# A change to a kernel

A Trainium2 kernel in raw Bass. Each change is traced through the code before it is run; then its result is given, and at the end why.

## The inputs

The reference program's inputs, by name, type and shape:

~~~text
L0_attn_hidden_states: float32 [8, 256, 256]
L0_attn_in_proj_w: float32 [4640, 256]
L0_attn_z_bias: float32 [256]
L0_attn_conv_w: float32 [4352, 4]
L0_attn_conv_b: float32 [4352]
L0_attn_D: float32 [32]
L0_attn_out_proj_w: float32 [256, 256]
L0_attn_norm1_w: float32 [256]
L0_attn_norm2_w: float32 [256]
L0_attn_gate_w: float32 [1024, 256]
L0_attn_up_w: float32 [1024, 256]
L0_attn_down_w: float32 [256, 1024]
L0_ffn_W: float32 [256, 256]
L0_ffn_gate_w: float32 [8, 256]
L0_ffn_A: float32 [8, 16, 256]
L0_ffn_B: float32 [8, 256, 16]
L1_attn_Wq: float32 [256, 256]
L1_attn_bq: float32 [256]
L1_attn_Wk: float32 [256, 256]
L1_attn_bk: float32 [256]
L1_attn_Wv: float32 [256, 256]
L1_attn_bv: float32 [256]
L1_attn_Wo: float32 [256, 256]
L1_attn_bo: float32 [256]
L1_ffn_router_w: float32 [64, 256]
L1_ffn_router_bias: float32 [64]
L1_ffn_gate_w: float32 [64, 64, 256]
L1_ffn_up_w: float32 [64, 64, 256]
L1_ffn_down_w: float32 [64, 256, 64]
L1_ffn_sh_gate_w: float32 [2, 256, 256]
L1_ffn_sh_up_w: float32 [2, 256, 256]
L1_ffn_sh_down_w: float32 [2, 256, 256]
~~~

## The kernel

This version passes the check below. Parts that the changes do not touch are left out, as marked.

~~~python
from contextlib import ExitStack
import concourse.bass as bass
from concourse import mybir
ALU = mybir.AluOpType
ACT = mybir.ActivationFunctionType
AX = mybir.AxisListType
F32 = mybir.dt.float32
BF16 = mybir.dt.bfloat16
U32 = mybir.dt.uint32
P = 128
D = 256
DC = D // P
SEQ = 256
TOKENS = 8 * SEQ
GROUP = 512
ROUNDS = TOKENS // GROUP
# ... lines 17 to 38 left out
NOWHERE = 4 * TOKENS * TOPK
# ... lines 40 to 59 left out
    def full(self, key, r):
        b, n = self.place[key, r]
        return self.full_sems[b], self.base[b] + n + 1
# ... lines 63 to 74 left out
def sandwich(nc, A, out):
    with ExitStack() as ctx:
# ... lines 77 to 86 left out
        banks = [ctx.enter_context(nc.psum_tensor(f"bank{i}", [P, 512], F32)) for i in (0, 1)]
        both_cb = [ctx.enter_context(nc.psum_tensor(f"bank{i}_{i + 1}", [P, 2, 512], F32)) for i in (2, 4, 6)]
        banks += [pair[:, i, :] for pair in both_cb for i in range(2)]
        full = [sem(f"bank_full{i}") for i in range(8)]
        drained = [sem(f"bank_drained{i}") for i in range(8)]
        xn_dram = nc.dram_tensor("xn_dram", (1 + TOKENS, D), F32, kind="Internal").ap()
        y_dram = nc.dram_tensor("y_dram", (TOKENS * TOPK, D), F32, kind="Internal").ap()
        cum_dram = nc.dram_tensor("cum_dram", (HEADS, SEQS, TRI), F32, kind="Internal").ap()
        x3_dram = nc.dram_tensor("x3_dram", (TOKENS, D), F32, kind="Internal").ap()
        sh_dram = nc.dram_tensor("sh_dram", (TOKENS, D), F32, kind="Internal").ap()
# ... lines 97 to 131 left out
        tmp = sb("tmp", [P, TILES, D])
# ... lines 133 to 208 left out
        before = sb("before", [P, TILES + 1, E1], BF16)
# ... lines 210 to 212 left out
        wts = sb("wts", [P, ROUNDS, TILES * TOPK])
# ... lines 214 to 217 left out
        LAST = ROUNDS - 1
# ... lines 219 to 231 left out
        for r in range(ROUNDS):
# ... lines 233 to 315 left out
        CREDIT = 16
        ZERO_FILL = 16 * (1 + TOKENS * TOPK // GROUP)
# ... lines 318 to 367 left out
        sh_out = sem("sh_out")
# ... lines 369 to 378 left out
            + pieces(v_pad[:, :, :, :, :].rearrange("p t g e d -> p t (g e d)"), EG * D) \
            + pieces(hf[:, 4:6, :], EG * D)
        egu = [ew[3 * (g // 2) + g % 2].rearrange("p (k e j) -> p k e j", k=DC, e=EG) for g in range(EGROUPS)]
        edn = [ew[3 * p + 2].rearrange("p (e d) -> p e d", e=EG) for p in range(EPAIRS)]
        xg = [(xin, hn, xf, x1)[g // 4][:, g % 4, :] for g in range(EGROUPS)]
        xgT = [uT[:, i, :].rearrange("p (g k s) -> p g k s", g=2, k=DC) for i in range(2)]
        small = w_lora[:, :, :].rearrange("p k n -> p (k n)")
        esg = [small[:, i * P:(i + 1) * P].rearrange("p (g f) -> p g f", g=2) for i in range(2)]
        eh = [small[:, (2 + i) * P:(3 + i) * P] for i in range(2)]
        ehT = [small[:, (4 + i) * P:(5 + i) * P] for i in range(2)]
        yt = [u[:, 2 * i:2 * i + 2, :] for i in range(2)] \
            + [uT_moe[:, i, :].rearrange("p (g d) -> p g d", g=2) for i in range(2)]
        yk = [hf[:, 2 * s:2 * s + 2, :].rearrange("p a b -> p (a b)").rearrange("p (k d) -> p k d", k=TOPK)
              for s in range(TILES)]
        shx = [piece.rearrange("p (a d) -> p a d", a=2)
               for home in (dec[:, :, :], turned_p[:, :, :], xc[:, :, :], sz[:, :, :], yg[:, :, :], w_sgu[:, :, :])
               for piece in pieces(home, 2 * D)]
        acc = [xin[:, s, :] for s in range(4)]
        ot = [tmp[:, s, :] for s in range(4)]
        tail = BankPlan(banks, full, drained)
        tail.base = plan.count
        for p in range(EPAIRS):
            tail.use(("XG", p), p % 2)
            tail.use(("GU", p), 2 + p % 2)
            tail.use(("HT", p), 4 + p % 2)
            for g in (2 * p, 2 * p + 1):
                tail.use(("YO", g), 6 + g % 2)
        sums = BankPlan(banks, full, drained)
        sums.base = [n + m for n, m in zip(tail.base, tail.count)]
        for i in range(TOKENS // P):
            sums.use(("SUM", i), i % 4)
        e_in = [sem(f"e_in{p}") for p in range(EPAIRS)]
        xg_in = [sem(f"xg_in{g}") for g in range(EGROUPS)]
        e_silu = signal("e_silu", EPAIRS)
        y_out = [sem(f"y_out{s}") for s in range(4)]
        tidx_ready = sem("tidx_ready")
        yidx_ready = sem("yidx_ready")
        yk_in = [sem(f"yk_in{s}") for s in range(TILES)]
        shx_in = [sem(f"shx_in{q}") for q in range(TOKENS // P // 4)]
        var2 = signal("var2", TOKENS // P)
        rstd2 = signal("rstd2", TOKENS // P)
        out_ready = signal("out_ready", TOKENS // P)
        stored = [sem(f"stored{s}") for s in range(4)]
        chain2 = signal("dve_chain2", 3 * TOKENS // P)
        diag = [h1[:, 2 * i:2 * i + 2, :].rearrange("p t (k q) -> p (t k) q", q=P) for i in range(2)]
        diag_ready = sem("diag_ready")
        def load_experts(sp, p):
            for g in (2 * p, 2 * p + 1):
                sp.dma_start(egu[g], A["w_egu"][:, :, g * EG:(g + 1) * EG, :]).then_inc(e_in[p], 16)
                rows = slice(g % 2 * F1, g % 2 * F1 + F1)
                sp.dma_start(edn[p][rows, :, :], A["w_edn"][:, g * EG:(g + 1) * EG, :]).then_inc(e_in[p], 16)
        def load_results(eng, s, i):
# ... lines 431 to 442 stand in the diff
                sp.wait_ge(out_ready.sem, i + 1)
# ... lines 444 to 450 stand in the diff
                pe.wait_ge(*tail.before(("XG", p), 0))
                for i in range(2):
                    for k in range(DC):
                        o = (i * DC + k) * P
                        mm = pe.transpose(tail[("XG", p)][:, o:o + P], xg[2 * p + i][:, k * P:(k + 1) * P],
                                          ident[:, :])
                mm.then_inc(tail.fills(("XG", p)), 1)
            def gate_up(p):
                pe.wait_ge(*tail.drained(("XG", p), 0))
                pe.wait_ge(*tail.before(("GU", p), 0))
                pe.wait_ge(e_in[p], 64)
                for i in range(2):
                    for e in range(EG):
                        rows = slice(CAP * e, CAP * (e + 1))
                        for k in range(DC):
                            mm = pe.matmul(tail[("GU", p)][rows, i * P:(i + 1) * P], xgT[p % 2][:, i, k, rows],
                                           egu[2 * p + i][:, k, e, :], start=k == 0, stop=k == DC - 1)
                mm.then_inc(tail.fills(("GU", p)), 1)
            def turn_hidden(p):
                pe.wait_ge(*tail.drained(("GU", p), 0))
                pe.wait_ge(*tail.before(("HT", p), 0))
                pe.transpose(tail[("HT", p)][:, 0:P], eh[p % 2], ident[:, :]).then_inc(tail.fills(("HT", p)), 1)
            def down(p):
                pe.wait_ge(*tail.drained(("HT", p), 0))
                for g in (2 * p, 2 * p + 1):
                    pe.wait_ge(*tail.before(("YO", g), 0))
                for e in range(EG):
                    rows = slice(CAP * e, CAP * (e + 1))
                    for i in range(2):
                        hidden = slice(F1 * i, F1 * (i + 1))
                        mm = pe.matmul(tail[("YO", 2 * p + i)][rows, 0:D], ehT[p % 2][hidden, rows],
                                       edn[p][hidden, e, :], start=True, stop=True)
                        if e == EG - 1:
                            mm.then_inc(tail.fills(("YO", 2 * p + i)), 1)
            turn(0)
            gate_up(0)
# ... lines 487 to 492 stand in the diff
                down(p)
            for i in range(TOKENS // P):
                s = i % TILES
                pe.wait_ge(*sums.before(("SUM", i), 0))
                settle(pe)
                pe.wait_ge(yk_in[s], 16 * (i // TILES + 1))
                settle(pe)
                pe.wait_ge(diag_ready, i + 1)
                for k in range(TOPK):
# ... lines 502 to 508 stand in the diff
                    .then_inc(tail.drains(("XG", p)), 1)
            def gate(p):
                act.wait_ge(*tail.full(("GU", p), 0))
                act.activation(esg[p % 2], tail[("GU", p)][:, 0:2 * P].rearrange("p (g j) -> p g j", g=2)[:, :, 0:F1],
                               ACT.Silu).then_inc(e_silu.sem, 1)
            def turned_hidden(p):
                act.wait_ge(*tail.full(("HT", p), 0))
                act.activation(ehT[p % 2], tail[("HT", p)][:, 0:P], ACT.Copy).then_inc(tail.drains(("HT", p)), 1)
            turned_tokens(0)
            gate(0)
            for p in range(EPAIRS):
                if p + 1 < EPAIRS:
                    turned_tokens(p + 1)
# ... lines 522 to 527 stand in the diff
                for k in range(TOPK):
                    w = wts[:, i // TILES, i % TILES * TOPK + k:i % TILES * TOPK + k + 1]
                    ins = act.activation(diag[i % 2][:, k, :], ident[:, :], ACT.Copy, scale=w)
                ins.then_inc(diag_ready, 1)
            diagonals(0)
            diagonals(1)
            for s in range(4):
                act.wait_ge(y_out[s], 16 * EGROUPS // 4)
            for s in range(TILES):
                load_results(act, s, s)
            for i in range(TOKENS // P):
                if i + 2 < TOKENS // P:
                    diagonals(i + 2)
                else:
                    act.wait_ge(*sums.full(("SUM", i), 0))
                if i + TILES < TOKENS // P:
                    load_results(act, i % TILES, i + TILES)
        def tail_pool(pool):
            def gather(g):
                if g == 12:
                    pool.wait_ge(x3_out, 16 * ROUNDS + CREDIT)
                pool.indirect_dma_start(
                    out=xg[g], out_offset=None, in_=xn_dram,
                    in_offset=bass.IndirectOffsetOnAxis(ap=tidx[:, g:g + 1], axis=0)).then_inc(xg_in[g], 16)
            def scatter(g):
                pool.wait_ge(*tail.drained(("YO", g), 0))
                pool.indirect_dma_start(
                    out=y_dram, out_offset=bass.IndirectOffsetOnAxis(ap=yidx[:, g:g + 1], axis=0),
                    in_=yt[g // 2 % 4][:, g % 2, :], in_offset=None, bounds_check=TOKENS * TOPK - 1,
                    oob_is_err=False).then_inc(y_out[g // 2 % 4], 16)
            pool.wait_ge(xn_out, 16 * ROUNDS + CREDIT)
            pool.wait_ge(zero_filled, ZERO_FILL)
            pool.wait_ge(tidx_ready, 1)
            for g in range(EGROUPS):
                gather(g)
            pool.wait_ge(yidx_ready, 1)
            for g in range(EGROUPS):
                scatter(g)
            for i in range(TOKENS // P):
                s = i % TILES
                pool.wait_ge(var2.sem, i + 1)
                pool.tensor_tensor(rs[:, s:s + 1], ve[:, s:s + 1], half[:, 0:1], ALU.pow)\
                    .then_inc(rstd2.sem, 1)
        def tail_vector(dve, shared_gate, routed_chosen_logits, routed_top, routed_weights):
            def result_rows():
                steps = [0]
                def step(ins):
                    steps[0] += 1
                    ins.then_inc(table_chain, 1)
                    dve.wait_ge(table_chain, steps[0])
                step(dve.scalar_tensor_tensor(row_f[:, :], table[:, 0, :], 64.0, table[:, 1, :], ALU.mult, ALU.add))
                step(dve.tensor_copy(row_u[:, :], row_f[:, :]))
                dve.tensor_scalar(tidx[:, :], row_u[:, :], 2, None, ALU.logical_shift_right).then_inc(tidx_ready, 1)
                step(dve.tensor_scalar(empty[:, :], row_f[:, :], 0.0, float(NOWHERE), ALU.is_equal, ALU.mult))
                dve.scalar_tensor_tensor(yidx[:, :], row_f[:, :], -float(TOPK), empty[:, :], ALU.add, ALU.add)\
                    .then_inc(yidx_ready, 1)
            def gate(p):
                dve.wait_ge(e_silu.sem, e_silu.at(0, p + 1))
                dve.tensor_tensor(eh[p % 2].rearrange("p (g f) -> p g f", g=2), esg[p % 2],
                                  tail[("GU", p)][:, 0:2 * P].rearrange("p (g j) -> p g j", g=2)[:, :, F1:P],
                                  ALU.mult).then_inc(tail.drains(("GU", p)), 1)
            def results(p):
                if p >= 4:
                    dve.wait_ge(y_out[p % 4], 32 * (p // 4))
                for i in range(2):
                    key = ("YO", 2 * p + i)
                    dve.wait_ge(*tail.full(key, 0))
                    dve.tensor_copy(yt[p % 4][:, i, :], tail[key][:, 0:D]).then_inc(tail.drains(key), 1)
            result_rows()
            for g in range(2):
                shared_gate(g, 1, g, LAST)
            routed_chosen_logits(LAST)
            routed_top(LAST)
            routed_weights(LAST)
            gate(0)
            for p in range(EPAIRS):
                if p + 1 < EPAIRS:
                    gate(p + 1)
                results(p)
            count = [0]
            def link(ins):
                count[0] += 1
                ins.then_inc(chain2.sem, 1)
                dve.wait_ge(chain2.sem, count[0])
            def finish(i):
                s = i % TILES
                dve.wait_ge(rstd2.sem, i + 1)
                dve.wait_ge(stored[i % 4], CREDIT + 16 * (i // 4))
                a = acc[s]
                link(dve.tensor_scalar(a, a, mv[:, s, 0:1], rs[:, s:s + 1], ALU.subtract, ALU.mult))
                dve.tensor_tensor(ot[i % 4], shx[i][:, 1, :], a, ALU.add).then_inc(out_ready.sem, 1)
            for i in range(TOKENS // P):
                s = i % TILES
                dve.wait_ge(shx_in[i // 4], 128)
                dve.wait_ge(*sums.full(("SUM", i), 0))
                dve.tensor_tensor(acc[s], sums[("SUM", i)][:, 0:D], shx[i][:, 0, :], ALU.add)\
                    .then_inc(sums.drains(("SUM", i)), 1)
                dve.wait_ge(*sums.drained(("SUM", i), 0))
                link(dve.bn_stats(stats[:, s, :], acc[s]))
                settle(dve)
                link(dve.bn_aggr(mv[:, s, :], stats[:, s, :]))
                dve.tensor_scalar(ve[:, s:s + 1], mv[:, s, 1:2], EPS, None, ALU.add).then_inc(var2.sem, 1)
                if i >= 1:
                    finish(i - 1)
            finish(TOKENS // P - 1)
        def head_of(p, e):
            return 4 * (4 * (p // 8) + 2 * (p % 2) + e) + p % 8 // 2
        block = ctx.enter_context(nc.Block())
        def tok(r, n=GROUP, o=0):
            return slice(r * GROUP + o, r * GROUP + o + n)
        @block.sync
        def _(sp):
            for b in drained:
                sp.sem_inc(b, 1)
            for free in (x3_out, sh_out, xn_out, *stored):
                sp.sem_inc(free, CREDIT)
            sp.dma_start(xin[:, :, :], A["x"][0:GROUP, :].rearrange("(t p) d -> p t d", p=P)).then_inc(x_in, 16)
            for dst, name in ((ident[:, :], "ident"), (iota[:, :], "iota"), (parity[:, :], "parity"),
                              (cstage[:, 1, 0:2 * P], "qkey_mask"),
                              (cstage[:, 0, TRI:512], "earlier"),
                              (row_parts[:, :, :], "row_parts"),
                              (chan[:, :, :], "chan"), (conv_w[:, :, :], "conv_w"), (conv_b[:, :], "conv_b")):
                sp.dma_start(dst, A[name]).then_inc(consts_in, 16)
            edges = [0] + [2 * D + HEADS + 2 * P * n for n in (*PROJ_PAIRS, PAIRS)]
            for lo, hi, landed in zip(edges, edges[1:], w_proj):
                sp.dma_start(w_in[:, :, lo:hi], A["w_in"][:, :, lo:hi]).then_inc(landed, 16)
                if landed is w_proj[1]:
                    sp.wait_ge(w_proj[0], 16)
            def load_weights(g):
                if g == 1:
                    sp.dma_start(w_out[:, :, :], A["w_out"]).then_inc(w_sem["out"], 16)
                    sp.dma_start(w_gu[:, 0, :], A["w_gu"][:, 0, :]).then_inc(w_sem["ffn"], 16)
                if g == 3:
                    sp.dma_start(w_gu[:, 1, :], A["w_gu"][:, 1, :]).then_inc(w_sem["ffn"], 16)
                if g == 5:
                    sp.dma_start(w_dn[:, :, :], A["w_dn"]).then_inc(w_sem["ffn"], 16)
                if g == 7:
                    sp.dma_start(w_lora[:, :, :], A["w_lora"]).then_inc(w_sem["lora"], 16)
                    sp.dma_start(w_lb[:, :], A["w_lb"]).then_inc(w_sem["lora"], 16)
                if g == 9:
                    sp.dma_start(w_att[:, :, :, :], A["w_att"]).then_inc(w_sem["att"], 16)
                if g == 11:
                    sp.dma_start(att_rows[:, :, :], A["att_rows"].broadcast_to([P, 2, D])).then_inc(w_sem["att"], 16)
                    sp.dma_start(w_rt[:, :, :], A["w_rt"]).then_inc(w_sem["moe"], 16)
                    sp.dma_start(rt_bias[:, :], A["rt_bias"].broadcast_to([P, E1])).then_inc(w_sem["moe"], 16)
                if g == 13:
# ... lines 674 to 678 left out
            def broadcast_rows(r):
# ... lines 680 to 686 left out
                if r > 1:
                    sp.wait_ge(sh_out, 16 * (r - 1) + CREDIT)
                    settle(sp)
                for g in range(2 * PAIRS):
                    p, b = steps[g]
                    h = head_of(p, 0)
                    if g == 3 and r > 0:
                        store_rows(r - 1)
                        sp.wait_ge(x3_out, 16 * r + CREDIT)
# ... lines 696 to 701 left out
                    if r == 0:
                        load_weights(g)
                        if g == 15:
                            sp.wait_ge(pads_zero, PADS)
                        if g >= 15 and g - 15 < TOKENS * TOPK // GROUP:
                            fill_results(g - 15)
                if r == 0:
                    sp.dma_start(xn_dram[0:1, :], xf[0:1, 0, :]).then_inc(zero_filled, 16)
            def store_rows(r):
                sp.wait_ge(u_ready.sem, u_ready.at(r, 8))
                settle(sp)
                sp.dma_start(xn_dram[tok(r, GROUP, 1), :].rearrange("(t p) d -> p t d", p=P),
                             xf[:, :, :]).then_inc(xn_out, 16)
                sp.wait_ge(x3_ready.sem, x3_ready.at(r, 2))
                settle(sp)
                sp.dma_start(x3_dram[tok(r), :].rearrange("(t p) d -> p t d", p=P),
                             x1[:, :, :]).then_inc(x3_out, 16)
            def store_shared(r):
                for j in range(2):
                    sp.wait_ge(*plan.drained(("SD", j), r))
                    settle(sp)
                sp.dma_start(sh_dram[tok(r), :].rearrange("(t p) d -> p t d", p=P),
                             tmp[:, :, :]).then_inc(sh_out, 16)
            def ahead_x(r):
                sp.wait_ge(xn_out, 16 * r + CREDIT)
                settle(sp)
                sp.wait_ge(zero_filled, ZERO_FILL)
                settle(sp)
                sp.dma_start(xf[:, :, :], A["x"][tok(r + 1), :]
                             .rearrange("(t p) d -> p t d", p=P)).then_inc(x_ahead, 16)
            def next_x(r):
                sp.wait_ge(x_free.sem, x_free.at(r, 2))
                settle(sp)
                sp.dma_start(xin[:, :, :], A["x"][tok(r + 1), :]
                             .rearrange("(t p) d -> p t d", p=P)).then_inc(x_in, 16)
            for r in range(LAST):
                broadcast_rows(r)
                ahead_x(r)
                next_x(r)
                if r > 0:
                    store_shared(r - 1)
            broadcast_rows(LAST)
            for w in range(2):
                sp.wait_ge(*plan.full(("BC", PAIRS - 1, w), LAST))
            for p in range(3):
                load_experts(sp, p)
            sp.wait_ge(y_added.sem, y_added.at(LAST, 64))
            load_experts(sp, 3)
            sp.wait_ge(x_free.sem, x_free.at(LAST, 2))
            for p in (4, 5):
                load_experts(sp, p)
            store_shared(LAST - 1)
            sp.wait_ge(*plan.full(("W", 1), LAST))
# ... lines 755 to 762 stand in the diff
                pe.wait_ge(mix_ready.sem, mix_ready.at(r + 1, 1 + j))
            else:
                pe.wait_ge(u_ready.sem, u_ready.at(r, 2 * n - 1 + j))
            pe.wait_ge(*plan.before(key, r))
            for c in range(DC):
                for i in range(2):
                    mm = pe.transpose(plan.of(key, r)[:, c * HALF + i * P:c * HALF + (i + 1) * P],
                                      src[:, 2 * j + i, c * P:(c + 1) * P], ident[:, :])
            mm.then_inc(plan.fills(key, r), 1)
        def linear(pe, key, w, cols, r):
            pe.wait_ge(*plan.before(key, r))
            n = cols.stop - cols.start
            for k in range(DC):
                mm = pe.matmul(plan[key][0:n, :], w[:, k, cols], uT[:, k, :], start=k == 0, stop=k == DC - 1)
            mm.then_inc(plan.fills(key), 1)
        def first_linears(pe, stage, parts, r, turned_round):
            for j in range(2):
                pe.wait_ge(*plan.drained(("T", stage, j), turned_round))
                tokens = slice(j * HALF, (j + 1) * HALF)
                for key, w, cols in parts:
                    if j == 0:
                        pe.wait_ge(*plan.before(key, r))
                    n = cols.stop - cols.start
                    for k in range(DC):
                        mm = pe.matmul(plan[key][0:n, tokens], w[:, k, cols], uT[:, k, tokens],
                                       start=k == 0, stop=k == DC - 1)
                    if j == 1:
                        mm.then_inc(plan.fills(key), 1)
        def on_diagonal(bank):
            return bank[:, :].rearrange("p (b n) -> p b n", n=P)[:, 0:3:2, :]
        def x_block(t, q, hq):
            return x_pad[:, t, q * P + 32 * hq:q * P + 32 * (hq + 1)]
        def of_pair(k):
            b, c, e = k // 8, k // 4 % 2, k // 2 % 2
            return b, c, e, [(8 * c + 2 * g + e, slice(32 * g, 32 * g + 32)) for g in (2 * (k % 2), 2 * (k % 2) + 1)]
        def pair_banks(key):
            return both_cb[plan.bank_of[key] // 2 - 1]
        def diagonals_apart(x):
            return x.rearrange("p (b n) -> p b n", n=P)[:, 0:3:2, :]
        @block.tensor
        def _(pe):
            pe.wait_ge(consts_in, 144)
            pe.wait_ge(*plan.before(("T", "mix", 0), -1))
            pe.wait_ge(zeros_ready, 1)
            pe.wait_ge(ahead_var.sem, ahead_var.at(0, 1))
            for n in range(16):
                pe.matmul(plan.of(("T", "mix", 0), -1)[:, :], zeros_bf[:, 0:P], zeros_bf[:, :], start=True, stop=True)
            for j in range(2):
                transposes(pe, "mix", 0, u, j, -1)
            pe.wait_ge(w_proj[0], 16)
            def route(j, d):
                key = ("R", j)
# ... lines 815 to 833 left out
            def shared_down(j, d, tiles=(0, 1)):
                key = ("SD", j)
                if tiles[0] == 0:
                    for g in range(SHF // P // 2):
                        pe.wait_ge(*plan.drained(("SU", (g, j)), d))
                    pe.wait_ge(*plan.before(key, d))
                for i in tiles:
                    t = 2 * j + i
                    for f in range(SHF // P):
                        mm = pe.matmul(plan.of(key, d)[:, i * D:(i + 1) * D], shared[:, f, t * P:(t + 1) * P],
                                       w_sdn[:, f, :], start=f == 0, stop=f == SHF // P - 1)
                if tiles[-1] == 1:
                    mm.then_inc(plan.fills(key, d), 1)
# ... lines 847 to 869 left out
            for r in range(ROUNDS):
# ... lines 871 to 1006 left out
                for j in range(2):
                    if r > 0:
                        if j == 0:
                            add_to_table(r - 1)
                        else:
                            shared_down(0, r - 1, (0,))
# ... lines 1013 to 1020 left out
                for j in range(2):
# ... lines 1022 to 1030 left out
                    if r > 0 and j == 0:
                        shared_down(0, r - 1, (1,))
                    if r > 0 and j == 1:
                        shared_down(1, r - 1)
# ... lines 1035 to 1120 left out
                        mm.then_inc(plan.fills(key), 1)
                def project_o(j):
                    pe.wait_ge(o_ready.sem, o_ready.at(r, 2 * j + 2))
                    pe.wait_ge(*plan.before(("W", j), r))
                    for i in range(2):
                        t = 2 * j + i
                        for c in range(DC):
                            mm = pe.matmul(plan[("W", j)][:, i * D:(i + 1) * D], oT[:, c, t * P:(t + 1) * P],
                                           w_att[:, c, 3, :], start=c == 0, stop=c == DC - 1)
                    mm.then_inc(plan.fills(("W", j)), 1)
                values(0)
                add_at = {9: (0, (0,)), 10: (0, (1,)), 11: (1, (0,)), 12: (1, (1,)), 13: (2, (0,)), 14: (2, (1,)),
                          15: (3, (0,)), 16: (3, (1,)), 17: (4, (0, 1)), 18: (5, (0, 1)), 20: (6, (0, 1))}
                fillers = {4: ("Q", 0, 1), 5: ("K", 0, 1), 6: ("Q", 1, 1), 7: ("K", 1, 1)}
                for n in range(APAIRS + LAG):
                    if n == 9:
                        for j in range(2):
                            pe.wait_ge(*plan.drained(("V", j), r))
                    if n in add_at:
                        add_o(*add_at[n])
                    scores(n if n < APAIRS else None, n - LAG if LAG <= n < APAIRS + LAG else None)
                    if n >= 4 and n % 4 == 0 and n <= APAIRS:
                        turn_maxima(n // 4 - 1)
                    if n == 0:
                        transposes(pe, "att", 3, u, 1, r)
                    if n == 1:
                        pe.wait_ge(*plan.drained(("T", "att", 1), r))
                        values(1)
                    if n in fillers:
                        queries_or_keys(*fillers[n])
                    if n == 17:
                        project_o(0)
                    if n in (18, 19) and r < LAST:
                        transposes(pe, "mix", 0, u, n - 18, r)
                    if n == 20 and r < LAST:
                        for j in range(2):
                            pe.wait_ge(*plan.drained(("T", "mix", j), r))
                        linear(pe, "dt", w_in, dt_cols, r + 1)
                add_o(7)
                transposes(pe, "moe", 4, xf, 0, r)
                if r < LAST:
                    linear(pe, ("X", 0), w_in, x_cols[0], r + 1)
                    project_o(1)
                    linear(pe, ("X", 1), w_in, x_cols[1], r + 1)
            project_o(1)
            route(0, LAST)
            for g in range(2):
                shared_hidden(g, 0, LAST)
            transposes(pe, "moe", 4, xf, 1, LAST)
            route(1, LAST)
            for g in range(2):
                shared_hidden(g, 1, LAST)
# ... lines 1173 to 1180 stand in the diff
            def turned(stage, j, r, scale=None):
                key = ("T", stage, j)
                act.wait_ge(*plan.full(key, r))
                cols = slice(j * HALF, (j + 1) * HALF)
                if scale is None:
                    ins = act.activation((uT_moe if stage == "moe" else uT)[:, :, cols], plan.of(key, r)[:, :]
                                         .rearrange("p (c n) -> p c n", c=DC), ACT.Copy)
                else:
                    for c in range(DC):
                        ins = act.activation(uT[:, c, cols], plan.of(key, r)[:, c * HALF:(c + 1) * HALF],
                                             ACT.Copy, scale=chan[:, c, scale:scale + 1])
                ins.then_inc(plan.drains(key, r), 1)
            def softplus(r):
                act.wait_ge(*plan.full("dt", r))
                act.activation(sp_a[:, :], plan["dt"][0:HEADS, :], ACT.Abs).then_inc(dt_abs.sem, 1)
                act.wait_ge(dt_abs.sem, dt_abs.at(r, 1))
                act.activation(sp_b[:, :], sp_a[:, :], ACT.Exp, scale=-1.0).then_inc(exp_dt.sem, 1)
                act.wait_ge(exp_dt.sem, exp_dt.at(r, 1))
                act.activation(sp_a[:, :], sp_b[:, :], ACT.Ln, bias=1.0).then_inc(dt_log.sem, 1)
            def gated(gk, uk, i, r, d):
                seq = ffn_steps(r)
                f = seq[i][2]
                act.wait_ge(*plan.full((gk, f), d))
                if i >= 2:
                    u2 = seq[i - 2][1]
                    act.wait_ge(*plan.drained((u2, seq[i - 2][2]), r if u2 == "U" else r - 1))
                act.activation(sg[:, i % 2, :], plan.of((gk, f), d)[:, :], ACT.Silu)\
                    .then_inc(plan.drains((gk, f), d), 1)
            def shared_sum(j, d):
                key = ("SD", j)
                act.wait_ge(*plan.full(key, d))
                act.activation(tmp[:, H[j], :], plan.of(key, d)[:, :]
                               .rearrange("p (t d) -> p t d", t=2), ACT.Copy).then_inc(plan.drains(key, d), 1)
            def expert_exp(d):
                act.wait_ge(top_ready.sem, top_ready.at(d, 1))
                act.activation(wk_moe[:, :, :], lk[:, :, :], ACT.Exp).then_inc(top_exp.sem, 1)
            act.wait_ge(pads_zero, 1)
            act.activation(empty[:, 0:TILES], half[:, :], ACT.Exp)
            for j in range(2):
                turned("mix", j, -1, 2)
            softplus(0)
            act.wait_ge(consts_cast, 1)
            for r in range(ROUNDS):
                def first_tap(key, dst, j):
                    act.wait_ge(*plan.full(key, r))
                    act.activation(dst, plan[key][:, :], ACT.Identity, bias=conv_b[:, j:j + 1],
                                   scale=conv_w[:, j, TAPS - 1:TAPS]).then_inc(tap0.sem, 1)
                def tap_product(p):
                    key = ("BC", p, 1)
                    if p > 2:
                        act.wait_ge(conv_sum.sem, conv_sum.at(r, p - 2))
                    x = plan[key][:, :].rearrange("p (b l) -> p b l", b=SEQS)[:, :, 0:SEQ - TAPS + 1]
# ... lines 1233 to 1281 left out
                if r > 1:
                    act.wait_ge(sh_out, 16 * (r - 1) + CREDIT)
# ... lines 1284 to 1301 left out
                    for t in (2 * j, 2 * j + 1):
                        act.wait_ge(*plan.full(("L", t), r))
                        act.activation(lg0[:, t, :], plan[("L", t)][:, D:D + EXPERTS0], ACT.Copy)\
                            .then_inc(lora_lg.sem, 1)
                for j in range(2):
                    if j == 1:
                        act.wait_ge(lora_top.sem, lora_top.at(r, 2))
                        act.activation(wk[:, H[1], 0:2], wk[:, H[1], 0:2], ACT.Exp).then_inc(lora_exp.sem, 1)
                        if r > 0:
                            shared_sum(0, r - 1)
                    act.wait_ge(*plan.full(("LT", j), r))
                    act.activation(hwT[:, j * HALF:(j + 1) * HALF], plan[("LT", j)][:, 0:HALF],
                                   ACT.Copy).then_inc(plan.drains(("LT", j)), 1)
                def keep_queries_or_keys(name, c, j):
                    key, cols = (name, c, j), slice(j * HALF, (j + 1) * HALF)
                    act.wait_ge(*plan.full(key, r))
                    for e in range(2):
                        if name == "Q":
                            ins = act.activation(qT[e][:, c, cols], plan.of(key, r)[:, cols], ACT.Identity,
                                                 bias=qbias[:, c, e:e + 1], scale=parity[:, 6 + e:7 + e])
                        else:
                            ins = act.activation(kT[e][:, c, cols], plan.of(key, r)[:, cols], ACT.Identity,
                                                 bias=kbias[:, c, e:e + 1], scale=parity[:, 4 + e:5 + e])
                    ins.then_inc(plan.drains(key), 1)
                turned("att", 0, r)
                if r > 0:
                    shared_sum(1, r - 1)
                for c in range(DC):
                    for name in "QK":
                        keep_queries_or_keys(name, c, 0)
                turned("att", 1, r)
                keep_queries_or_keys("Q", 0, 1)
                for k in range(APAIRS):
                    act.wait_ge(*plan.full(("ST", k), r))
                    if k >= 6:
                        act.wait_ge(*plan.full(("OT", (k - 6) // 2), r))
                    act.activation(prT[k % 6], pair_banks(("ST", k))[:, :, 0:TRI], ACT.Exp)\
                        .then_inc(plan.drains(("ST", k)), 1)
                    if k < 3:
                        keep_queries_or_keys("KQK"[k], (k + 1) // 2, 1)
                    if k in (13, 14) and r < LAST:
                        turned("mix", k - 13, r, 2)
                if r < LAST:
                    softplus(r + 1)
                turned("moe", 0, r)
            def shared_silu(g, j):
                act.wait_ge(*plan.full(("SG", (g, j)), LAST))
                if j == 1:
                    act.wait_ge(*plan.drained(("SU", (g, 0)), LAST))
                act.activation(sg[:, g, :], plan.of(("SG", (g, j)), LAST)[:, :], ACT.Silu)\
                    .then_inc(plan.drains(("SG", (g, j)), LAST), 1)
            for g in range(2):
                shared_silu(g, 0)
# ... lines 1355 to 1364 stand in the diff
                pool.wait_ge(var_ready.sem, var_ready.at(r, n))
                pool.tensor_tensor(rs[:, cols], ve[:, cols], half[:, cols], ALU.pow).then_inc(rstd_ready.sem, 1)
            def ahead_power(r, n):
                pool.wait_ge(ahead_var.sem, ahead_var.at(r, n))
                pool.tensor_tensor(rs1[:, :], ve1[:, :], half[:, :], ALU.pow).then_inc(ahead_rstd.sem, 1)
            pool.memset(half[:, :], -0.5).then_inc(pads_zero, 1)
            pool.memset(x_pad[:, :, :], 0.0).then_inc(pads_zero, 1)
            pool.memset(before[:, :, :], 0.0).then_inc(pads_zero, 1)
            pool.memset(table[:, :, :], 0.0).then_inc(pads_zero, 1)
            pool.wait_ge(pads_zero, PADS - 3)
            ahead_power(0, 1)
            ahead_power(0, 2)
            pool.wait_ge(mix_ready.sem, mix_ready.at(0, 2))
            pool.memset(v_pad[:, :, :, :, :], 1.0).then_inc(pads_zero, 1)
            pool.memset(xf[:, :, :], 0.0).then_inc(pads_zero, 1)
            pool.memset(nmax[:, :, :, :], 0.0).then_inc(pads_zero, 1)
            pool.wait_ge(pads_zero, PADS)
            def spread_rows(d):
                pool.wait_ge(groups_ready.sem, groups_ready.at(d, 1))
                settle(pool)
                for h in range(2):
                    pool.tensor_tensor(oh_rows[:, :, h, :], in_group[:, :, :], row_parts[:, h, :].unsqueeze(2)
                                       .broadcast_to([P, TILES * TOPK, EGROUPS]), ALU.mult)\
                                           .then_inc(rows_ready.sem, 1)
                pool.wait_ge(rows_ready.sem, rows_ready.at(d, 2))
                settle(pool)
                pool.tensor_scalar(row_parts[:, 0, :], row_parts[:, 0, :], float(GROUP * TOPK // 64), None, ALU.add)\
                    .then_inc(row_chain.sem, 1)
                pool.wait_ge(row_chain.sem, row_chain.at(d, 1))
                settle(pool)
            for r in range(ROUNDS):
                for g in range(2 * PAIRS):
                    pool.wait_ge(crow_in[g % CROWS], (r * (2 * PAIRS // CROWS) + g // CROWS) * 16 + 16)
                    settle(pool)
                    for e in range(2):
                        diagonal = crow[g % CROWS][:, e, :].rearrange("p (b l) -> p b l", l=P)[:, 0:3:2, :]
                        pool.affine_select(diagonal, diagonal, pattern=[[0, 2], [1, P]], base=0,
                                           channel_multiplier=-1, compare_op=ALU.is_ge,
                                           fill=1e30).then_inc(masked.sem, 1)
                    p = g // 2
                    if g % 2 == 1 and 2 <= p < PAIRS - 1:
                        pool.wait_ge(tap3.sem, tap3.at(r, p - 1))
                        pool.wait_ge(*plan.drained(("BC", p, 1), r))
                        settle(pool)
                        x = bc[:, p % 3, 1, :].rearrange("p (b l) -> p b l", b=SEQS)[:, :, TAPS - 1:SEQ]
                        pool.tensor_tensor(x, x, last_product, ALU.add).then_inc(conv_sum.sem, 1)
                def keep_causal(ks):
                    for k in ks:
                        pool.wait_ge(*plan.drained(("ST", k), r))
                        settle(pool)
                        for i in range(2):
                            x = prT[k % 6][:, i, 0:SEQ].rearrange("p (b n) -> p b n", n=P)
                            pool.affine_select(x, x, pattern=[[0, 2], [1, P]], base=0, channel_multiplier=-1,
# ... lines 1418 to 1434 left out
        def _(dve):
# ... lines 1436 to 1622 left out
            for r in range(ROUNDS):
# ... lines 1624 to 1863 left out
                def routed_norm(j):
                    answered()
                    if j == 0:
                        dve.wait_ge(zero_filled, ZERO_FILL)
                        dve.wait_ge(xn_out, r * 16 + CREDIT)
# ... lines 1869 to 1886 left out
                def outputs(f):
# ... lines 1888 to 1891 left out
                    if f == 0 and r > 0:
                        dve.wait_ge(sh_out, 16 * r + CREDIT)
# ... lines 1894 to 2005 left out
def kernel(**inputs):
# ... lines 2007 to 2014 left out
    out = nc.dram_tensor("out_dram", (TOKENS, D), F32, kind="ExternalOutput").ap()
# ... lines 2016 to 2018 left out
~~~

## The check

Each version is built for the chip and then run in the instruction-level simulator with its race detector on. The run must end, and the outputs must be finite and agree with the reference within bounds. A version can fail by a data race, a semaphore race, a deadlock, NaN or inf, wrong values, a read of memory that it has not written, or a refusal by the build. The simulator fills memory that was never written with NaN and refuses most reads of bytes that still belong to an earlier tile.

## Change 1, to the kernel above

~~~diff
--- before.py
+++ after.py
@@ -431,12 +431,17 @@
             eng.dma_start(yk[s].rearrange("p k d -> p (k d)"),
                           y_dram[i * P * TOPK:(i + 1) * P * TOPK, :].rearrange("(p k) d -> p (k d)", k=TOPK))\
                               .then_inc(yk_in[s], 16)
-        def tail_sync(sp):
+        def tail_sync(sp, store_shared):
             sp.wait_ge(tidx_ready, 1)
             sp.wait_ge(top_ready.sem, top_ready.at(LAST, 1))
             sp.wait_ge(x3_out, 16 * ROUNDS + CREDIT)
-            sp.wait_ge(sh_out, 16 * ROUNDS + CREDIT)
-            for i in range(TOKENS // P):
+            sums_at = {1: (0, 1), 2: (2, 3), 3: (4, 5), 4: (6, 7), 5: (8, 9), 6: (10, 11, 12), 7: (13, 14, 15)}
+            for p, i in [(p, i) for p in sums_at for i in sums_at[p]]:
+                if i == sums_at[p][0]:
+                    sp.wait_ge(*tail.full(("HT", p), 0))
+                if i == 12:
+                    store_shared(LAST)
+                    sp.wait_ge(sh_out, 16 * ROUNDS + CREDIT)
                 for n, sums_dram in enumerate((sh_dram, x3_dram)):
                     sp.dma_start(shx[i][:, n, :], sums_dram[i * P:(i + 1) * P, :]).then_inc(shx_in[i // 4], 16)
             for i in range(TOKENS // P):
@@ -444,7 +449,7 @@
                 sp.dma_start(out[i * P:(i + 1) * P, :], ot[i % 4]).then_inc(stored[i % 4], 16)
             for s in range(4):
                 sp.wait_ge(stored[s], 16 * (TOKENS // P // 4) + CREDIT)
-        def tail_tensor(pe):
+        def tail_tensor(pe, shared_down):
             def turn(p):
                 for g in (2 * p, 2 * p + 1):
                     pe.wait_ge(xg_in[g], 16)
@@ -487,6 +492,8 @@
             for p in range(EPAIRS):
                 if p + 1 < EPAIRS:
                     turn(p + 1)
+                if p == 0:
+                    shared_down(1, LAST)
                 turn_hidden(p)
                 if p + 1 < EPAIRS:
                     gate_up(p + 1)
@@ -502,7 +509,7 @@
                     mm = pe.matmul(sums[("SUM", i)][:, 0:D], diag[i % 2][:, k, :], yk[s][:, k, :],
                                    start=k == 0, stop=k == TOPK - 1)
                 mm.then_inc(sums.fills(("SUM", i)), 1)
-        def tail_scalar(act):
+        def tail_scalar(act, shared_sum):
             def turned_tokens(p):
                 act.wait_ge(*tail.full(("XG", p), 0))
                 act.activation(xgT[p % 2].rearrange("p g k s -> p (g k s)"), tail[("XG", p)][:, :], ACT.Copy)\
@@ -522,6 +529,8 @@
                 turned_hidden(p)
                 if p + 1 < EPAIRS:
                     gate(p + 1)
+                if p == 0:
+                    shared_sum(1, LAST)
             def diagonals(i):
                 if i >= 2:
                     act.wait_ge(*sums.full(("SUM", i - 2), 0))
@@ -755,8 +764,7 @@
             for p in (6, 7):
                 load_experts(sp, p)
             store_rows(LAST)
-            store_shared(LAST)
-            tail_sync(sp)
+            tail_sync(sp, store_shared)
         def transposes(pe, stage, n, src, j, r):
             key = ("T", stage, j)
             if n == 0:
@@ -1173,8 +1181,7 @@
             positions(LAST)
             shared_down(0, LAST)
             add_to_table(LAST)
-            shared_down(1, LAST)
-            tail_tensor(pe)
+            tail_tensor(pe, shared_down)
         @block.scalar
         def _(act):
             act.wait_ge(consts_in, 144)
@@ -1355,10 +1362,9 @@
             turned("moe", 1, LAST)
             for g in range(2):
                 shared_silu(g, 1)
-            for j in range(2):
-                shared_sum(j, LAST)
+            shared_sum(0, LAST)
             expert_exp(LAST)
-            tail_scalar(act)
+            tail_scalar(act, shared_sum)
         @block.gpsimd
         def _(pool):
             def power(n, cols, r):
~~~

### Trace

1. Hunks in order.
   - Hunk 1: `tail_sync` gains `store_shared`. The `sh_out` wait before all `shx` loads goes. Loads 0 to 15 are paced by `tail.full(("HT", p), 0)`, and `store_shared(LAST)` plus the `sh_out` wait run only at i = 12. It touches `shx`, `shx_in`, `sh_dram`, `x3_dram`, `tmp`, `sh_out`.
   - Hunks 2 and 3: `tail_tensor` takes `shared_down` and calls `shared_down(1, LAST)` at p == 0, after `turn(1)`. It touches the bank of ("SD", 1), `shared`, `w_sdn`.
   - Hunks 4 and 5: `tail_scalar` takes `shared_sum` and calls `shared_sum(1, LAST)` at p == 0, after `gate(1)`. It touches that bank and `tmp[:, H[1], :]`.
   - Hunk 6: SP no longer stores before the tail.
   - Hunk 7: PE no longer runs `shared_down(1, LAST)` before the tail.
   - Hunk 8: ACT does only `shared_sum(0, LAST)` before the tail.

2. Names. `store_shared` is a local function of the sync block, `shared_down` of the tensor block and `shared_sum` of the scalar block. Each is passed as an argument at its single tail call, so every new name resolves. The defaulted `tiles=(0, 1)` makes `shared_down(1, LAST)` wait for its SU drains and the bank, and increment the fill. No operand changes its engine or memory.

3. Bank order on PE. New order: `turn(0)` bank 0, `gate_up(0)` bank 2, `turn(1)` bank 1, `shared_down(1)`, `turn_hidden(0)` bank 4, `gate_up(1)` bank 3, `down(0)` banks 6 and 7. Since `tail.base = plan.count`, the first tail use of each bank waits for every plan use to be drained. Could SD 1 share a bank used before it? Banks 0, 1 or 2 would make PE wait for its own later matmul. The plan's `use` lines are among the omitted ones, so its bank is not known here.

4. Bank order on ACT. ACT runs `turned_tokens(0)`, `gate(0)`, `turned_tokens(1)`, `turned_hidden(0)`, `gate(1)`, `shared_sum(1)`. If SD 1 sat in bank 4, HT 0 would wait for a drain standing behind `turned_hidden(0)`; in bank 3, GU 1 likewise. In bank 5 the next user is HT 1, in 6 or 7 it is `down(0)`. Both come after `gate_up(1)`, so ACT can reach the sum. Nothing printed shows a blocked bank, and the placement fits 5, 6 or 7. This remains a risk only.

5. SU drains. `shared_down(1)` waits for ("SU", (g, 1)). DVE issues `shared_gate(g, 1, g, LAST)` after `result_rows()` and before its tail `gate(0)`. Neither needs a PE instruction later than `shared_down(1)`: the table additions precede the tail. PE therefore does not wait in a circle there.

6. SP progress. All `load_experts` calls and `store_rows(LAST)` stand before `tail_sync`. HT p for p = 1 to 7 depends on gathers, experts, ACT and DVE. None of these needs `shx`. Gather 12 waits for `x3_out` 80, raised by `store_rows(LAST)` before SP's first HT wait. `store_shared(LAST)` after HT 6 needs SD 0 and SD 1 drained, and the latter happens near pair 0. No SP cycle appears.

7. Early loads reading `sh_dram`. For i = 0 to 11 the rows are 0 to 1535, rounds 0, 1 and 2. SP's own last `sh_out` wait, in `broadcast_rows(3)`, is 16*2 + 16 = 48 and covers rounds 0 and 1. Who covers round 2? In `outputs`, DVE has `dve.wait_ge(sh_out, 16 * r + CREDIT)`, which is 64 at r = 3: three stores plus the credit. SP later waits for `u_ready`, `x3_ready` and `top_ready` of LAST. The calls of `outputs` are left out, but if it precedes any of those DVE increments, round 2 is ordered through DVE. Rows 1536 to 2047 are loaded after the wait for 80. `x3_dram` is covered wholly by `x3_out` 80.

8. Destinations of early loads. `shx` lies in `dec`, `turned_p`, `xc`, `sz`, `yg`, `w_sgu`. PE reads `w_sgu` in `shared_hidden`, before `tail_tensor`. SP has HT 1 full before the first load, and matmuls complete in program order on TensorE, as the Trainium skill's tensor engine page states, so those reads are over. The delayed `shared_down` reads `shared` and `w_sdn`, and it too stands before HT 1 on PE; the first lines of `ew` are not printed.

9. `tmp` against its new late store. `ot = [tmp[:, s, :] for s in range(4)]`, so `finish(i)` writes the tile that `store_shared(LAST)` reads with `tmp[:, :, :]`. In the old code SP waited for `sh_out` 80 before the first `shx` load, so `shx_in[0]` at 128 proved that the store had finished reading. What proves it now?

10. Run DVE by hand. Trip i = 0: waits `shx_in[0]` >= 128 (loads 0 to 3, eight DMAs times 16, issued after HT 1 and HT 2), then SUM 0 full. Trip i = 1: same `shx_in[0]`, then SUM 1. Then `finish(0)` waits `rstd2` >= 1 and `stored[0]` >= `CREDIT` = 16, which SP's start-up `sem_inc` already gave. It writes `ot[0] = tmp[:, 0, :]`. No term contains `sh_out` 80 or any SP event after i = 3.

11. Indirect paths to that write. SUM 0 needs `yk_in[0]`, whose load is issued by ACT after all `y_out`; those need Pool's scatters, which need YO drains. SUM 0 also needs `diag_ready`, from ACT. `rstd2` comes from Pool after `var2` from DVE. The whole chain contains HT 6 and HT 7 but never an SP instruction issued after HT 6. SP's branch from HT 6 full is: loads 10, 11, two waits, the store. It is parallel with PE's `down(6)`, pair 7, the scatters and SUM 0. Nothing joins the branches.

12. First join. `shx_in[3]`, loads 12 to 15, is issued after SP waits `sh_out` 80. DVE waits for it at i = 12, after `finish(0)` to `finish(10)`. `finish(4)` waits `stored[0]` >= 32, from an SP output store issued after that `sh_out` wait, so `finish(4)` onward is ordered. `finish(0)` to `finish(3)`, which overwrite all four tiles of `tmp`, are not.

13. Does ordinary timing save it? The store normally ends during pairs 6 and 7, well before SUM 0, so values would probably stay right. But a DMA's read is known finished only by its completion semaphore, as the Trainium skill's DMA page says a dependency needs. The accesses stay unordered.

14. Weighing. The certain fault is the unordered pair: DMA read of `tmp` by `store_shared(LAST)` and DVE writes of `ot[0]` to `ot[3]`. It exists whatever the schedule. A bank deadlock is possible only if the unseen plan places SD 1 in banks 0 to 4. The forecast is a data race reported on `tmp`.

Verdict before the run: it fails with a data race (chance of passing: 17 in 100).

### Result

The version failed with a data race.

~~~text
RaceCondition: Single-core race (core 0)
WRITE(tmp) without proper synchronization with prior op READ(tmp) that updates sh_out to 80, but this WRITE only waited on sh_out >= 64. The prior op is SDMA packets on HWDGE queue of SP (qSPDynamicHW) engines 0,1,2,3,4,5,6,7,8,9,10,11,12,13,14,15 (#251 on engine 0).
Prior Instruction I-634 :  SP DMACopy out=[dt.float32@sh_dram_set+393216:[[256, 128], [32768, 4], [1, 256]]] in=[dt.float32@tmp_set:[[1024, 128], [256, 4], [1, 256]]] queue=qSPDynamicHW mode=Copy oob_is_err=True cce_op=AluOpType.bypass single_packet=False ant_dge_precooked=True  update:S[sh_out]+=16
Current Instruction I-13275 : DVE TensorTensor wait:S[dve_chain2]>=5 out=[dt.float32@tmp_set:[[1024, 128], [1, 256]]] in=[dt.float32@dec_set+256:[[2304, 128], [1, 256]], dt.float32@xin_set:[[1024, 128], [1, 256]]] op=AluOpType.add  update:S[out_ready]++1
~~~

## Trying a fix

Steps 9 to 12 found it. The READ of `tmp` is `store_shared(LAST)`, raising `sh_out` to 80. The WRITE is `finish(0)` after link 5; its 64 is the older wait in `outputs`. DVE needs its own wait for 80, which also covers `finish(1)` to `finish(3)`.

~~~diff
--- before.py
+++ after.py
@@ -622,4 +622,6 @@
                 s = i % TILES
                 dve.wait_ge(rstd2.sem, i + 1)
+                if i == 0:
+                    dve.wait_ge(sh_out, 16 * ROUNDS + CREDIT)
                 dve.wait_ge(stored[i % 4], CREDIT + 16 * (i // 4))
                 a = acc[s]
~~~

`16 * ROUNDS + CREDIT` is 80, the credit plus all four stores, so every read of `tmp` is over before `ot[0]` is written, and DVE's order covers the later tiles. The store needs HT 6 and the SD drains, while DVE has already issued every `gate` and `results`; no circle forms. The remaining risk is a fault in omitted lines that this race hid, such as a later access to a reused buffer. Chance of passing: 88 in 100.

The patched version passed the check.

The run confirms that the DVE wait closes the reported race and shows no second fault; it was not made on a chip. This cures the fault: every write of `ot` now follows the late store's reads. Nothing of the change is undone: trips 0 and 1 still form their sums before the wait, and only the end of `finish(0)`, the DVE work after it and the work that waits for these give up running beside the store.

## Why change 1 failed

A store's source may be overwritten only after its read is proved over, and here the store's full semaphore count is the proof to wait for. The rule decides the message, and the DMA page of the Trainium skill agrees that the full count shows that the data has landed.

Before the change, SP's wait ahead of the first `shx` load made every `shx_in` count carry that proof to DVE. On a chip nothing orders the two in the failing version either. An overwrite before the read would corrupt `sh_dram`, though usual timing probably avoids it (not run).

The trace in hindsight. The forecast was right, and by the right cause. Steps 9 to 12 decided it, with step 12 correctly bounding the exposed writes to `finish(0)` to `finish(3)`. Step 13 is false in "known finished only by its completion semaphore": within one queue of one DMA engine, a later packet's write also comes after an earlier packet's read. `finish(0)` waits on no later SP DMA, so the finding stands. Steps 3 and 4 rested on the left-out plan. The patched version keeps the same bank order and passes, which settles the doubt about a bank deadlock. Step 7's ordering of round 2 rested on left-out calls; the message's `sh_out >= 64` shows that DVE held that count, and the pass supports the rest.

To carry over. When a store and its completion wait are moved later than loads whose semaphore another engine waits on, check whether that load semaphore was also the proof that the store's source buffer was free, and look for aliases of the buffer such as `ot` over `tmp`.
